# A change to a kernel

A Trainium2 kernel in raw Bass. Each change is traced through the code before it is run; then its result is given, and at the end why.

## The inputs

The reference program's inputs, by name, type and shape:

~~~text
x: float32 [2, 64, 96, 96]
L0_conv_n1_g: float32 [64]
L0_conv_n1_b: float32 [64]
L0_conv_w3: float32 [64, 1, 3, 3]
L0_conv_b3: float32 [64]
L0_conv_w5: float32 [64, 1, 5, 5]
L0_conv_b5: float32 [64]
L0_conv_w7: float32 [64, 1, 7, 7]
L0_conv_b7: float32 [64]
L0_conv_gate_w: float32 [64, 64]
L0_conv_gate_b: float32 [64]
L0_conv_proj_w: float32 [64, 64]
L0_conv_proj_b: float32 [64]
L0_conv_n2_g: float32 [64]
L0_conv_n2_b: float32 [64]
L0_conv_q_w: float32 [64, 64]
L0_conv_q_b: float32 [64]
L0_conv_k_w: float32 [64, 64]
L0_conv_k_b: float32 [64]
L0_conv_v_w: float32 [64, 64]
L0_conv_v_b: float32 [64]
~~~

## The kernel

This version passes the check below. Parts that the changes do not touch are left out, as marked.

~~~python
from contextlib import ExitStack
import numpy as np
import concourse.bass as bass
from concourse import mybir
F32 = mybir.dt.float32
F16 = mybir.dt.float16
ALU = mybir.AluOpType
ACT = mybir.ActivationFunctionType
AX = mybir.AxisListType
RMAX = bass.bass_isa.ReduceOp.max
B, C, H, W = 2, 64, 96, 96
P = 128
N = H * W
# ... lines 14 to 16 left out
CH = 512
HCH = CH // 2
NCH = NHALF // CH
NBLK = N // CH
NPAIR = N // (2 * P)
NQT = CH // P
NVIS = NQT * NCH
GP = 4
NG = NPAIR // GP
NSLOT = 12
H_ACT, H_DVE = 2, 3
KW = 7
PAD = KW // 2
# ... lines 30 to 34 left out
GROUPS, COLS = 4, 4
NK = C // GROUPS
NSET = NK // COLS
WN = WINDOWS * W
TAP_COLS = NK * KW
BAND_ROWS = 4
# ... lines 41 to 51 stand in the diff
ROUNDING = 1.0 + 2.0 ** -10
ONE = 2.0 ** 14
M_ROW = 1.0 / (ONE * 64)
def program(nc, x, x_rows, conv_w, per_row, per_channel, matrices, matrices_t, out):
    with ExitStack() as ctx:
        def sb(name, shape, dt=F32):
            return ctx.enter_context(nc.sbuf_tensor(name, shape, dt))
        def sem(name):
            return ctx.enter_context(nc.semaphore(name))
        def flat(t):
            return t.rearrange("p a b -> p (a b)")
        f_dram = nc.dram_tensor("f_scratch", (B, C, N), F32, kind="Internal").ap()
        ident = sb("ident", [P, P])
        ident16 = sb("ident16", [P, P], F16)
        ones = sb("ones", [P, P])
# ... lines 67 to 70 left out
        core = sb("core", [P, P])
# ... lines 72 to 79 left out
        N_XR, N_BANDS = B * NK * WINDOWS * XW, TAP_COLS * WROWS
        N_E, N_Q = NSLOT * 2 * CH, NHALF
        arena = sb("arena", [P, N_E + 2 * N_Q + NHALF])
        xr = arena[:, 0:N_XR].rearrange("p (b k w x) -> p b k w x", b=B, k=NK, w=WINDOWS)
        bands = arena[:, N_XR:N_XR + N_BANDS].rearrange("p (m r) -> p m r", r=WROWS)
        E = arena[:, 0:N_E].rearrange("p (t s c) -> p t s c", s=NSLOT, t=2)
# ... lines 86 to 90 left out
        N_QS = 2 * 3 * CH // 2
        QS = arena2[:, 0:N_QS].bitcast(F16).rearrange("p (s k c) -> p s k c", s=2, k=3)
        accA = arena2[:, N_QS:N_QS + 2 * CH].rearrange("p (s c) -> p s c", s=2)
        accB = arena2[:, N_QS + 2 * CH:N_QS + 3 * CH]
# ... lines 95 to 105 left out
        aff1 = sb("aff1", [P, B, 2, NK])
        aff = sb("aff", [P, 2])
        spread = sb("spread", [P, 2])
        reach = sb("reach", [P, 2])
        mean_abs = sb("mean_abs", [P, 1])
        grec = sb("grec", [P, 1])
# ... lines 112 to 127 stand in the diff
        V = vals[:].rearrange("p (t h c) -> p t h c", h=2, c=C)
        T = E[:, 0, 0:4, :]
        gs = E[:, 1, 0:4, :]
        QH, QL, KH, KL = QQ[:, 0, :], QQ[:, 1, :], KK[:, 0, :], KK[:, 1, :]
        ps = ctx.enter_context(nc.psum_tensor("ps", [P, 8, CH], F32))
        S_BANK, MX_BANK, ACC_BANK = 0, 4, 6
        SUM_BANK = MX_BANK
        GS_PAIRS = 4
        STAT_BANK = 3
# ... lines 137 to 141 left out
        xr_in = [[sem(f"xr_in{b}{q}") for q in range(NSET)] for b in range(B)]
# ... lines 143 to 164 left out
        norm_done = sem("norm_done")
# ... lines 166 to 173 left out
        proj_ready = sem("proj_ready")
        x1_ready = sem("x1_ready")
# ... lines 176 to 188 left out
        v_out = sem("v_out")
        mx_ready = sem("mx_ready")
        mx_free = sem("mx_free")
# ... lines 192 to 198 stand in the diff
        pv_free = sem("pv_free")
        adda_free = sem("adda_free")
        addb_free = sem("addb_free")
        accb_out = sem("accb_out")
        dumped = [sem("dumped0"), sem("dumped1")]
        sum_ready = sem("sum_ready")
# ... lines 205 to 214 stand in the diff
        QK_CHUNKS = [(0, 0)] + [(1, c) for c in range(NCH)] + [(0, c) for c in range(1, NCH)]
        ITEMS = QK_CHUNKS + [(2, g) for g in range(NCH)]
        LOOK = 3
        LATE = 2
        ITEM_BANK = (2, 3, 6)
# ... lines 220 to 226 left out
        def blk(b, j):
            return NBLK * b + j
        def slot_of(par, p):
            return (NPAIR * par + p) % NSLOT
        def is_seeded(b, p):
            return b in SEEDED and p % 2 == 1 and p >= 3
        SEEDS = sum(is_seeded(SEEDED[0], p) for p in range(NPAIR))
        def seeds_before(b, j, p):
# ... lines 235 to 242 stand in the diff
            def load_x(b):
                for h in (0, 1):
                    sp.dma_start(xs[C * h:C * h + C, :], x[b, :, h * NHALF:(h + 1) * NHALF]).then_inc(x_ready, 16)
            def load_rows(b):
                for q in range(NSET):
                    at = slice(COLS * q, COLS * q + COLS)
                    sp.dma_start(xr[:, b, at, :, :], x_rows[b, :, at, :, :]).then_inc(xr_in[b][q], 16)
# ... lines 250 to 257 left out
            def get_convolved(b, q):
                for half in (0, 1):
                    sp.dma_start(f[C * half + q:C * half + C:NSET, :], f_dram[b, q:C:NSET, half * NHALF:(half + 1) * NHALF]
# ... lines 261 to 269 left out
            for h in (0, 1):
                at = slice(C * h, C * h + C)
                sp.dma_start(wT[at, :, at], matrices_t[:, :, :]).then_inc(mat_in, 16)
                sp.dma_start(wnat[at, :, at], matrices[:, :, :]).then_inc(nat_in, 16)
# ... lines 274 to 304 left out
            def attend(b, i, par, store, queries=True, max_queries=True):
# ... lines 306 to 309 left out
                if queries:
                    if not (b == 0 and par == 0 and isinstance(i, int) and i == 0):
                        sp.wait_ge(s_ready, NPAIR * n)
# ... lines 313 to 316 left out
                if not (b == 0 and isinstance(i, int) and i == 0):
                    sp.wait_ge(o_ready, n)
                for h in (1, 0):
                    sp.dma_start(xst[C * h:C * h + C, par, :], x1[C * par:C * par + C, bass.ds(here + h * HCH, HCH)]
                                 ).then_inc(xst_ready[par], 16)
                if store:
                    store_out(b, i - 1, before, par)
            def store_out(b, i, at, par):
                sp.wait_ge(o_ready, blk(b, 2 * i + par) + 2)
# ... lines 326 to 328 left out
            for b in range(B):
# ... lines 330 to 347 left out
                store_out(b, NCH - 1, (NCH - 1) * CH, 0)
                store_out(b, NCH - 1, (NCH - 1) * CH, 1)
            for par in (0, 1):
                sp.wait_ge(o_stored[par], 32 * (B * NBLK // 2 + 1))
        @block.gpsimd
        def _(pool):
            band = shifts[0:K_ROWS, :, :]
            nc.gpsimd.memset(band, 0.0).then_inc(pool_step, 1)
            nc.gpsimd.memset(ident[:], 0.0).then_inc(pool_step, 1)
            nc.gpsimd.memset(ones[:], 1.0).then_inc(const_ready, 1)
            nc.gpsimd.memset(flat(wT[:]), 0.0).then_inc(const_ready, 1)
            nc.gpsimd.memset(flat(wnat), 0.0).then_inc(const_ready, 1)
# ... lines 360 to 370 left out
            nc.gpsimd.affine_select(out=ident[:], in_=ident[:], compare_op=ALU.not_equal, fill=1.0, base=0,
                                    pattern=[[-1, P]], channel_multiplier=1).then_inc(const_ready, 1)
            nc.gpsimd.memset(one16[:], ONE).then_inc(const_ready, 1)
            nc.gpsimd.sem_inc(adda_free, NSLOT)
# ... lines 375 to 377 left out
            for k in range(NSET):
                for e, w in enumerate((0, WINDOWS - 1)):
                    pool.wait_ge(rows_scaled, NK + COLS * (k + 1))
                    at = xr[:, 1, COLS * k:COLS * k + COLS, w, PAD:PAD + W]
                    nc.gpsimd.tensor_tensor(at, at, edges[:, e:e + 1].unsqueeze(2).to_broadcast([P, COLS, W]), ALU.mult
                                            ).then_inc(xr_ready, 1)
            def add_a(n, p):
                e = E[:, 0, slot_of(n % 2, p), :]
                pool.wait_ge(e_ready, NPAIR * n + p + 2)
                pool.wait_ge(adda_free, NSLOT + NPAIR * n + p)
# ... lines 388 to 432 stand in the diff
                    at = f[:, c * CH:(c + 1) * CH]
                    nc.gpsimd.tensor_tensor(at, at, gs[:, c % 3, :], ALU.mult).then_inc(fg_ready, 1)
                pool.wait_ge(spread_ready, b + 1)
                nc.gpsimd.partition_all_reduce(reach[:], spread[:], P, RMAX).then_inc(reach_ready, 1)
                for c, (which, chunk) in enumerate(QK_CHUNKS):
                    n = 2 * NCH * b + c
                    cols = slice(chunk * CH, (chunk + 1) * CH)
                    hi, lo = ((QH, QL), (KH, KL))[which]
                    pool.wait_ge(t_ready, n + 1)
                    pool.wait_ge(hi_ready, n + 1)
                    nc.gpsimd.tensor_tensor(lo[:, cols], T[:, c % 4, :], hi[:, cols], ALU.subtract).then_inc(lo_ready, 1)
# ... lines 444 to 450 stand in the diff
            def exponentials(n, p):
                m = NPAIR * n + p
                buf = p % 2
                act.wait_ge(s_ready, m + 1)
                act.wait_ge(pv_free, m + 1)
                act.wait_ge(adda_free, m + 1)
                if m >= NSLOT:
                    was, q = divmod(m - NSLOT, NPAIR)
                    b, j = divmod(was, NBLK)
                    if j < LASTS:
                        act.wait_ge(dumped[q // 2 % 2], dumps_before(b, j, q // 2) + 16)
                    else:
                        act.wait_ge(addb_free, NPAIR * b + q + 1)
                nc.scalar.activation(E[:, :, slot_of(n % 2, p), :],
                                     ps[:, S_BANK + 2 * buf:S_BANK + 2 * buf + 2, :],
                                     ACT.Exp, scale=bnd[:, 6:7]).then_inc(e_ready, 1)
# ... lines 467 to 483 stand in the diff
                    act.wait_ge(mb_ready, n)
                nc.scalar.activation(negm[:], m4[:].unsqueeze(2).to_broadcast([P, NQT, P]), ACT.Copy, scale=-M_ROW
                                     ).then_inc(nm_ready, 1)
            def place_maxima(n):
                act.wait_ge(mb_ready, n + 1)
# ... lines 489 to 498 stand in the diff
                    exponentials(n, p)
                    if p == ROW_SUMS + 3 and j:
                        copy_row_sums(n - 1, S_BANK)
                    if p + 2 < NPAIR and is_seeded(b, p + 2):
# ... lines 503 to 510 stand in the diff
                        place_maxima(n + 1)
            def root(n):
                act.wait_ge(var_ready, n + 1)
                nc.scalar.activation(var[:, 1:2], var[:, 0:1], ACT.Sqrt).then_inc(root_ready, 1)
            def scale_rows(b, k):
                at = xr[:, b, k, :, PAD:PAD + W]
                nc.scalar.activation(at, at, ACT.Identity, bias=aff1[:, b, 1, k:k + 1], scale=aff1[:, b, 0, k:k + 1]
                                     ).then_inc(rows_scaled, 1)
            def take_bands(i):
                act.wait_ge(bands_ps, i + 1)
                nc.scalar.activation(bands[:, :, BAND_ROWS * i:BAND_ROWS * i + BAND_ROWS].rearrange("p m r -> p r m"),
                                     ps[:, i, 0:BAND_ROWS * TAP_COLS].rearrange("p (r m) -> p r m", r=BAND_ROWS), ACT.Copy
# ... lines 523 to 525 left out
            for b in range(B):
# ... lines 527 to 530 left out
            for b in range(B):
                if b:
                    act.wait_ge(adda_free, NSLOT + pair0(b, 0) - GS_PAIRS)
                    act.wait_ge(addb_free, NPAIR * b - GS_PAIRS)
                for c in range(NCH):
                    n = NCH * b + c
                    act.wait_ge(gate_ready, n + 1)
                    if c >= 3:
                        act.wait_ge(fg_ready, n - 2)
                    nc.scalar.activation(gs[:, c % 3, :], ps[:, c % 2, :], ACT.Sigmoid,
# ... lines 541 to 549 stand in the diff
                    act.wait_ge(f_out[BESIDE % 2], 16 * COLS * (BESIDE // 2))
                    nc.scalar.activation(evac[:, BESIDE % 2, :, :], ps[:, 4:8, 0:WN], ACT.Copy).then_inc(conv_out, 1)
                act.wait_ge(x1_spread, b + 1)
                nc.scalar.activation(spread[:, 1:2], spread[:, 1:2], ACT.Sqrt).then_inc(spread_ready, 1)
                root(B + b)
                act.wait_ge(aff_ready, B + b + 1)
                for c in range(H_ACT):
                    nc.scalar.activation(f[:, c * CH:(c + 1) * CH], x1[:, c * CH:(c + 1) * CH], ACT.Identity, bias=aff[:, 1:2],
                                         scale=aff[:, 0:1]).then_inc(h_act, 1)
                act.wait_ge(scale_ready, b + 1)
                for i, (which, chunk) in enumerate(ITEMS):
                    bank = ITEM_BANK[i % 3]
                    if i == len(ITEMS) - 1:
                        widen_maxima(blk(b, 0))
                    if which == 2:
                        act.wait_ge(v_ps, NCH * b + chunk + 1)
                        nc.scalar.activation(vals[:, chunk * CH:(chunk + 1) * CH], ps[:, bank, :], ACT.Copy).then_inc(v_out, 1)
                    else:
# ... lines 568 to 572 left out
                        nc.scalar.activation((QH, KH)[which][:, chunk * CH:(chunk + 1) * CH], ps[:, bank, :], ACT.Identity,
                                             bias=plus, scale=by).then_inc(hi_ready, 1)
                        nc.scalar.activation(T[:, i % 4, :], ps[:, bank, :], ACT.Identity,
                                             bias=plus, scale=by).then_inc(t_ready, 1)
                place_maxima(blk(b, 0))
                for j in range(NBLK):
# ... lines 579 to 585 stand in the diff
            def chain(ins):
                steps[0] += 1
                ins.then_inc(dve_step, 1)
                dve.wait_ge(dve_step, steps[0])
            dve.sem_inc(o_ready, 1)
            dve.sem_inc(mx_free, 1)
            def row_masks():
                chain(nc.vector.tensor_reduce(fold[:], ident[:].rearrange("p (g i) -> p i g", g=GROUPS), AX.X, ALU.add))
                nc.vector.tensor_reduce(edges[:, 0:1], fold[:, 0:PAD], AX.X, ALU.add)
                nc.vector.tensor_reduce(edges[:, 1:2], fold[:, WROWS + PAD:WIN], AX.X, ALU.add)
                chain(nc.vector.tensor_reduce(edges[:, 2:3], fold[:, PAD:PAD + WROWS], AX.X, ALU.add))
                chain(nc.vector.tensor_scalar(edges[:, 0:2], edges[:, 0:2], -1.0, 1.0, ALU.mult, ALU.add))
                nc.vector.tensor_scalar(core[:], ones[:], edges[:, 2:3], None, ALU.mult).then_inc(core_ready, 1)
            def joint_kernel():
                dve.wait_ge(cw_in, 16)
                r = slice(0, K_ROWS)
                chain(nc.vector.tensor_tensor(wsum[r, :], wraw[r, 0, :], wraw[r, 1, :], ALU.add))
                nc.vector.tensor_tensor(wsum[r, :], wsum[r, :], wraw[r, 2, :], ALU.add).then_inc(wsum_ready, 1)
            def weight_norms():
                dve.wait_ge(nat_in, 32)
                dve.wait_ge(prm_in, 16)
                for k in (0, 1):
                    nc.vector.tensor_reduce(wstat[:, k:k + 1], wnat[:, k, :], AX.X, ALU.add,
# ... lines 609 to 614 left out
            def moments(n, share, gamma=None):
                bank = STAT1_BANK[n] if n < B else STAT_BANK
                dve.wait_ge(st_ps, 2 * n + 1)
                chain(nc.vector.tensor_scalar(tot[:], ps[:, bank, 0:2], share, None, ALU.mult))
                chain(nc.vector.tensor_tensor(dev[:, 0:1], mv[:, 0:1], tot[:, 0:1], ALU.subtract))
                nc.vector.tensor_tensor(dev[:, 1:2], dev[:, 0:1], dev[:, 0:1], ALU.mult).then_inc(st_in, 1)
                nc.vector.tensor_reduce(mean_abs[:], tot[:, 0:1], AX.X, ALU.max, apply_absolute_value=True)
                chain(nc.vector.tensor_scalar(tot[:, 0:1], tot[:, 0:1], -1.0, None, ALU.mult))
                dve.wait_ge(st_ps, 2 * n + 2)
                chain(nc.vector.scalar_tensor_tensor(out=tot[:, 1:2], in0=ps[:, bank, 2:3], scalar=share,
                                                     in1=tot[:, 1:2], op0=ALU.mult, op1=ALU.add))
                nc.vector.tensor_scalar(var[:, 0:1], tot[:, 1:2], EPS, None, ALU.add).then_inc(var_ready, 1)
                dve.wait_ge(root_ready, n + 1)
                chain(nc.vector.reciprocal(tot[:, 1:2], var[:, 1:2]))
# ... lines 629 to 636 left out
            def norm(n, gamma, beta):
                moments(n, 1.0 / P, gamma)
                nc.vector.scalar_tensor_tensor(out=aff[:, 1:2], in0=aff[:, 0:1], scalar=tot[:, 0:1], in1=prm[:, beta:beta + 1],
                                               op0=ALU.mult, op1=ALU.add).then_inc(aff_ready, 1)
            def row_stats(b):
# ... lines 642 to 646 left out
                nc.vector.bn_aggr(mv[:], flat(bn1[:])).then_inc(st_in, 1)
            def row_norm(b):
                dve.wait_ge(rowp_in, 16)
                moments(b, 1.0 / H)
                chain(nc.vector.tensor_scalar(aff1[:, b, 0, :], rowp[:, 0, :], tot[:, 1:2], None, ALU.mult))
                nc.vector.scalar_tensor_tensor(out=aff1[:, b, 1, :], in0=aff1[:, b, 0, :], scalar=tot[:, 0:1],
                                               in1=rowp[:, 1, :], op0=ALU.mult, op1=ALU.add).then_inc(aff_ready, 1)
            def mask_rows(k):
                dve.wait_ge(rows_scaled, COLS * (k + 1))
                for e, w in enumerate((0, WINDOWS - 1)):
                    at = xr[:, 0, COLS * k:COLS * k + COLS, w, PAD:PAD + W]
                    nc.vector.tensor_scalar(at, at, edges[:, e:e + 1], None, ALU.mult).then_inc(xr_ready, 1)
            def take_convolved(s):
# ... lines 660 to 662 left out
                nc.vector.tensor_copy(evac[:, s % 2, :, :], ps[:, conv_bank(s):conv_bank(s) + 4, 0:WN]).then_inc(conv_out, 1)
            def reduce_max(m, v, bank=MX_BANK):
# ... lines 665 to 667 left out
                nc.vector.reduce_max(flat(mxp[:])[:, v:v + 1], flat(ps[:, bank:bank + 2, :]), AX.X).then_inc(mx_free, 1)
# ... lines 669 to 673 left out
            def add_b(b, n, p):
                e = E[:, 1, slot_of(n % 2, p), :]
                dve.wait_ge(e_ready, NPAIR * n + p + 2)
                if p == 1:
                    nc.vector.tensor_tensor(ps[:, SUM_BANK, :], E[:, 1, slot_of(n % 2, 0), :], e, ALU.add).then_inc(addb_free, 2)
# ... lines 679 to 698 stand in the diff
                    dve.wait_ge(norm_done, n)
                at = slice(k * HCH // RECS, (k + 1) * HCH // RECS)
                nc.vector.reciprocal(rec[:, at], rsum[:, at]).then_inc(rec_ready, 1)
# ... lines 702 to 717 stand in the diff
                dve.wait_ge(norm_done, n + 1)
                dve.wait_ge(xst_ready[j % 2], done + 32)
                dve.wait_ge(o_stored[j % 2], done + 32)
                nc.vector.scalar_tensor_tensor(out=ot[:, j % 2, :], in0=pvt[:], scalar=prm[:, VB:VB + 1],
# ... lines 722 to 729 stand in the diff
                            if j:
                                reduce_max(NVIS * (n + 1) + AHEAD + p, AHEAD + p)
                            else:
                                v = p + p // 8
                                reduce_max(NVIS * (n + 1) + v, v)
# ... lines 735 to 760 stand in the diff
                mask_rows(k)
            row_stats(1)
            take_convolved(0)
            row_norm(1)
            nc.vector.tensor_copy(ident16[:], ident[:]).then_inc(const_ready, 1)
# ... lines 766 to 768 left out
            for b in range(B):
                def x1_stats(c):
                    dve.wait_ge(x1_ready, NCH * b + c + 1)
                    at = x1[:, c * CH:(c + 1) * CH]
                    nc.vector.bn_stats(bn[:, c, :], at).then_inc(bn_done, 1)
                for c in range(NCH):
                    n = NCH * b + c
                    dve.wait_ge(proj_ready, n + 1)
                    if c == 0:
                        dve.wait_ge(x_ready, 32 * (b + 1))
                    at = x1[:, c * CH:(c + 1) * CH]
                    nc.vector.scalar_tensor_tensor(out=at, in0=ps[:, PROJ_BANK + c % 2, :], scalar=prm[:, PB:PB + 1],
                                                   in1=xs[:, c * CH:(c + 1) * CH], op0=ALU.add,
                                                   op1=ALU.add).then_inc(x1_ready, 1)
                    if c:
# ... lines 784 to 798 stand in the diff
                nc.vector.tensor_reduce(spread[:, 1:2], flat(bn[:])[:, 2:NCH * 6:3], AX.X, ALU.max).then_inc(x1_spread, 1)
                norm(B + b, G2, B2)
                def normalize_x1(first, last):
                    at = slice(first * CH, last * CH)
                    nc.vector.tensor_scalar(f[:, at], x1[:, at], aff[:, 0:1], aff[:, 1:2], ALU.mult, ALU.add).then_inc(h_dve, 1)
                dve.wait_ge(aff_ready, B + b + 1)
# ... lines 805 to 807 left out
                chain(nc.vector.scalar_tensor_tensor(out=bnd[:, 0:1], in0=reach[:, 0:1], scalar=mean_abs[:], in1=reach[:, 1:2],
                                                     op0=ALU.add, op1=ALU.add))
                chain(nc.vector.scalar_tensor_tensor(out=bnd[:, 0:1], in0=bnd[:, 0:1], scalar=tot[:, 1:2], in1=wmax[:, 4:5],
                                                     op0=ALU.mult, op1=ALU.mult))
                chain(nc.vector.tensor_tensor(bnd[:, 1:2], bnd[:, 0:1], wmax[:, 5:6], ALU.add))
                chain(nc.vector.scalar_tensor_tensor(out=bnd[:, 2:4], in0=wmax[:, 0:2], scalar=bnd[:, 1:2],
                                                     in1=wmax[:, 2:4], op0=ALU.mult, op1=ALU.add))
                chain(nc.vector.tensor_scalar(bnd[:, 2:4], bnd[:, 2:4], 1e-12, ROUNDING / QK_TOP, ALU.max, ALU.mult))
                chain(nc.vector.reciprocal(bnd[:, 4:6], bnd[:, 2:4]))
                nc.vector.tensor_tensor(bnd[:, 7:9], bnd[:, 4:6], prm[:, QB:QB + 2], ALU.mult).then_inc(scale_ready, 1)
                chain(nc.vector.tensor_tensor(bnd[:, 6:7], bnd[:, 2:3], bnd[:, 3:4], ALU.mult))
                chain(nc.vector.tensor_scalar(bnd[:, 6:7], bnd[:, 6:7], C ** -0.5, None, ALU.mult))
# ... lines 820 to 822 left out
                for c in range(NVIS):
                    kc, qt = divmod(c, NQT)
                    reduce_max(NVIS * blk(b, 0) + c, NCH * qt + kc, FIRST_MX[c % 2])
                maxima(blk(b, 0))
                for j in range(NBLK):
# ... lines 828 to 838 stand in the diff
            pe.sem_inc(pv_free, NSLOT)
            def stats(n, of, bank=STAT_BANK, between=None):
                pe.wait_ge(st_in, n + 1)
                nc.tensor.matmul(ps[:, bank, 0:2], of[:], mv[:], start=True, stop=True).then_inc(st_ps, 1)
# ... lines 843 to 845 left out
                nc.tensor.matmul(ps[:, bank, 2:3], of[:], dev[:, 1:2], start=True, stop=True).then_inc(st_ps, 1)
            def scores(par, p, peers, seeds=None):
                if peers is not None:
                    pe.wait_ge(e_ready, peers + 1)
                keys = slice(p * P, (p + 1) * P)
                terms = ((KH[:, keys], 0), (KL[:, keys], 0), (KH[:, keys], 1), (one16[:], 2))
                if seeds is not None:
                    pe.wait_ge(seeded, seeds)
                    terms = terms[:3]
                for k, (of, part) in enumerate(terms):
                    for t in (0, 1):
                        rows = slice(C * t, C * t + C)
                        for h in (0, 1):
                            cols = slice(C * h, C * h + C)
                            a = nc.tensor.matmul(ps[cols, S_BANK + 2 * (p % 2) + t, :], of[rows, cols], QS[rows, par, part, :],
# ... lines 861 to 863 left out
            def weigh(par, p, n):
                pe.wait_ge(e_ready, n + 2)
                for t in (0, 1):
                    for r in (0, 1):
                        rows = slice(C * r, C * r + C)
                        a = nc.tensor.matmul(ps[C * t:C * t + C, ACC_BANK + r, :], V[rows, p, t, :],
                                             E[rows, t, slot_of(par, p), :], start=(p == 0), stop=(p == NPAIR - 1),
                                             skip_group_check=True)
                a.then_inc(pv_free, 1)
            def max_scores(half, qt, kc, m, bank=MX_BANK):
                for t in (0, 1):
                    rows = slice(C * t, C * t + C)
                    for h in (0, 1):
                        a = nc.tensor.matmul(ps[C * h:C * h + C, bank + t, :], QM[rows, half, qt * P + C * h:qt * P + C * h + C],
                                             KH[rows, kc * CH:(kc + 1) * CH], start=True, stop=True)
                a.then_inc(mx_ready, 1)
            def spread_maxima(n):
                pe.wait_ge(nm_ready, n + 1)
                for q in range(NQT):
                    for h in (0, 1):
                        a = nc.tensor.matmul(ps[C * h:C * h + C, S_BANK, q * P:(q + 1) * P], negm[:, q, 0:C], ident16[:],
# ... lines 885 to 905 stand in the diff
                n0 = pair0(b, j)
                staged = (b * NCH + i + par + 1) * 64
                max_staged = (b * NCH + i + par + 1) * 32
                ahead_staged = (b * NCH + i + 2) * 32
                def visit(p):
                    if p < NPAIR - AHEAD:
# ... lines 912 to 915 left out
                    elif looks == 2:
                        v = p - (NPAIR - AHEAD)
                        pe.wait_ge(mx_free, NVIS * (n + 2) + v + 1)
                        max_scores(par, v // NCH, v % NCH, NVIS * (n + 2) + v)
                for p in range(0, NPAIR, 2):
                    if p == 0 and looks:
                        pe.wait_ge(qm_in[1 - par], max_staged)
                    if p == NPAIR - AHEAD and looks == 2:
                        pe.wait_ge(qm_in[par], ahead_staged)
                    visit(p)
                    if p + 2 < NPAIR:
                        if p == ROW_SUMS + 2 and not first:
                            pe.wait_ge(rs_copied, n)
                        scores(par, p + 2, n0 + p + 1)
                        scores(par, p + 3, n0 + p + 2, seeds_before(b, j, p + 4) if is_seeded(b, p + 3) else None)
                    elif looks:
                        pe.wait_ge(m_ready, n + 2)
# ... lines 933 to 936 left out
                    if p == 0 and not first:
                        pe.wait_ge(acc_free, n)
# ... lines 939 to 945 stand in the diff
                    if first and looks and p < NPAIR - AHEAD and p % 8 == 6:
                        v = p + 1 + p // 8 + 1
# ... lines 948 to 952 left out
            for i in range(BAND_GROUPS):
                for k in range(BAND_ROWS):
                    for g in range(GROUPS):
                        a = nc.tensor.matmul(ps[GRP * g:GRP * g + GRP, i, k * TAP_COLS:(k + 1) * TAP_COLS],
# ... lines 957 to 959 left out
            for bank in (BAND_GROUPS, BAND_GROUPS + 1):
                nc.tensor.matmul(ps[:, bank, 0:GROUPS * TAP_COLS], shifts[0:K_ROWS, 0:P // GRP, :].rearrange("p r i -> p (r i)"),
# ... lines 962 to 965 left out
            def convolve(b, q, taps=range(KW)):
# ... lines 967 to 971 left out
                for dx in taps:
                    for g in range(GROUPS):
                        rows = slice(GRP * g, GRP * g + GRP)
                        for h in range(COLS):
                            k = COLS * q + h
                            a = nc.tensor.matmul(
                                ps[GRP * h:GRP * h + WROWS, conv_bank(s) + g, 0:WN].rearrange("p (w x) -> p w x", x=W),
# ... lines 979 to 987 left out
            convolve(0, 2)
            convolve(0, 3)
# ... lines 990 to 995 stand in the diff
                if b:
                    pe.wait_ge(e_ready, pair0(b, 0) + 1)
                def gate(c):
# ... lines 999 to 1001 left out
                    nc.tensor.matmul(ps[:, c % 2, :], wT[:, WG, :], f[:, c * CH:(c + 1) * CH], start=True,
                                     stop=True).then_inc(gate_ready, 1)
# ... lines 1004 to 1015 stand in the diff
                    nc.tensor.matmul(ps[:, PROJ_BANK + c % 2, :], wT[:, WP, :], f[:, c * CH:(c + 1) * CH], start=True,
                                     stop=True).then_inc(proj_ready, 1)
                    if b == 0 and c < KW:
                        convolve(1, NSET - 2, (c,))
                if b == 0:
                    convolve(1, NSET - 1, range(0, 3))
                    stats(2 * (B + b), ones, between=lambda: convolve(1, NSET - 1, (3,)))
                    convolve(1, NSET - 1, range(4, KW))
                else:
                    stats(2 * (B + b), ones)
                def block0_maxima(c):
                    kc, qt = divmod(c, NQT)
                    if c == 0:
                        pe.wait_ge(qm_in[0], 32 * (NCH * b + 1))
                    if qt == 0:
                        pe.wait_ge(hi_ready, 2 * NCH * b + kc + 2)
# ... lines 1032 to 1038 stand in the diff
                    if i >= 3:
                        if ITEMS[i - 3][0] == 2:
                            pe.wait_ge(v_out, NCH * b + ITEMS[i - 3][1] + 1)
                        else:
                            pe.wait_ge(t_ready, 2 * NCH * b + i - 2)
                    bank = ITEM_BANK[i % 3]
                    if which == 2:
                        for q in range(NQT):
                            t = NQT * chunk + q
                            a = nc.tensor.matmul(ps[:, bank, q * P:(q + 1) * P], f[:, t * P:(t + 1) * P], wT[:, WV, :],
                                                 start=True, stop=True)
                        a.then_inc(v_ps, 1)
                    else:
# ... lines 1052 to 1055 left out
                        nc.tensor.matmul(ps[:, bank, :], wT[:, WQ + which, :], f[:, chunk * CH:(chunk + 1) * CH], start=True,
# ... lines 1057 to 1059 left out
                spread_maxima(blk(b, 0))
                pe.wait_ge(qs_in[0], 64 * (NCH * b + 1))
                pe.wait_ge(v_out, NCH * (b + 1))
                pe.wait_ge(m_ready, blk(b, 0) + 1)
# ... lines 1064 to 1073 left out
            row_sums_of_parts(B * NBLK - 1, MX_BANK + 1)
# ... lines 1075 to 1090 left out
        to = first - (WROWS * w - PAD)
# ... lines 1092 to 1114 left out
~~~

## The check

Each version is built for the chip and then run in the instruction-level simulator with its race detector on. The run must end, and the outputs must be finite and agree with the reference within bounds. A version can fail by a data race, a semaphore race, a deadlock, NaN or inf, wrong values, a read of memory that it has not written, or a refusal by the build. The simulator fills memory that was never written with NaN and refuses most reads of bytes that still belong to an earlier tile.

## Change 1, to the kernel above

~~~diff
--- before.py
+++ after.py
@@ -41,11 +41,11 @@
 BAND_GROUPS = WROWS // BAND_ROWS
 K_ROWS = KW + 1
 AHEAD = 4
-ROW_SUMS = 12
+ROW_SUMS = 18
 LASTS = NBLK - 1
-DUMP_AFTER = (8, 9, 11, 12, 14, 15, 17, 18, 20, 21, 23, 25, 27, 29, 31, 33, 35, 35)
-NDUMP = len(DUMP_AFTER)
-DUMPS_SUMMED = 6
+NDUMP = NPAIR // 2
+FOLD_AFTER = (5, 8, 11)
+NFOLD = len(FOLD_AFTER)
 RECS = 8
 SEEDED = (0, 1)
 QK_TOP = 2.0 ** 14
@@ -112,16 +112,16 @@
         bnd = sb("bnd", [P, 10])
         one16 = sb("one16", [P, P], F16)
         QM = sb("QM", [P, 2, CH], F16)
-        mseed = sb("mseed", [P, 2, CH])
         mxp = sb("mxp", [P, NQT, NCH])
         m4 = sb("m4", [P, NQT])
         negm = sb("negm", [P, NQT, P], F16)
         accS = sb("accS", [P, CH])
-        accD = sb("accD", [P, 2, 2 * CH])
+        accD = sb("accD", [P, 2, 2, 2 * CH])
         pvc = sb("pvc", [P, 2, HCH])
-        pvx = sb("pvx", [P, HCH])
         pvt = sb("pvt", [P, HCH])
-        rsum = sb("rsum", [P, HCH])
+        fin = sb("fin", [P, 2, HCH])
+        rsum, pvs = fin[:, 0, :], fin[:, 1, :]
+        twice = sb("twice", [P, C])
         rec = sb("rec", [P, HCH])
         xst = sb("xst", [P, 2, HCH])
         ot = sb("ot", [P, 2, HCH])
@@ -192,7 +192,6 @@
         nm_ready = sem("nm_ready")
         mb_ready = sem("mb_ready")
         m_ready = sem("m_ready")
-        mseed_ready = sem("mseed_ready")
         seeded = sem("seeded")
         s_ready = sem("s_ready")
         e_ready = sem("e_ready")
@@ -205,10 +204,10 @@
         rs_ready = sem("rs_ready")
         rs_copied = sem("rs_copied")
         rec_ready = sem("rec_ready")
-        pv_summed = sem("pv_summed")
+        folded = sem("folded")
         acc_copied = sem("acc_copied")
         acc_free = sem("acc_free")
-        pv_turned = sem("pv_turned")
+        twice_ready = sem("twice_ready")
         xst_ready = [sem("xst_ready0"), sem("xst_ready1")]
         o_ready = sem("o_ready")
         o_stored = [sem("o_stored0"), sem("o_stored1")]
@@ -235,8 +234,12 @@
             return SEEDS * (NBLK * SEEDED.index(b) + j) + sum(is_seeded(b, q) for q in range(p))
         def pair0(b, j):
             return NPAIR * blk(b, j)
+        def dumped_block(b, j):
+            return LASTS * b + j
         def dumps_before(b, j, g):
-            return 16 * (NDUMP // 2 * (LASTS * b + j) + g // 2)
+            return 16 * (NDUMP // 2 * dumped_block(b, j) + g // 2)
+        def folds_before(d, i):
+            return 16 * (NFOLD * d + i)
         block = ctx.enter_context(nc.Block())
         @block.sync
         def _(sp):
@@ -388,45 +391,57 @@
                 nc.gpsimd.tensor_tensor(accA[:, n % 2, :], accA[:, n % 2, :], e, ALU.add).then_inc(adda_free, 1)
             def first_a(n):
                 pool.wait_ge(e_ready, NPAIR * n + 3)
+                if n >= 2:
+                    pool.wait_ge(rs_ready, n - 1)
                 nc.gpsimd.tensor_tensor(accA[:, n % 2, :], E[:, 0, slot_of(n % 2, 0), :], E[:, 0, slot_of(n % 2, 1), :],
                                         ALU.add).then_inc(adda_free, 2)
             def dump(b, j, g):
-                n, k = blk(b, j), g % 2
+                n, k, d = blk(b, j), g % 2, dumped_block(b, j)
                 at = slot_of(n % 2, 2 * g)
                 pool.wait_ge(e_ready, NPAIR * n + 2 * g + 3)
                 if g >= 2:
                     pool.wait_ge(dumped[k], dumps_before(b, j, g))
-                    pool.dma_start(accD[:, k, :], E[:, 1, at:at + 2, :].rearrange("p s c -> p (s c)"), accum_op=ALU.add
+                    pool.dma_start(accD[:, d % 2, k, :], E[:, 1, at:at + 2, :].rearrange("p s c -> p (s c)"), accum_op=ALU.add
                                    ).then_inc(dumped[k], 16)
                 else:
-                    if n:
-                        pool.wait_ge(accb_out, n)
-                    pool.dma_start(accD[:, k, :], E[:, 1, at:at + 2, :].rearrange("p s c -> p (s c)")).then_inc(dumped[k], 16)
-            def total(n):
+                    if d:
+                        pool.wait_ge(dumped[k], dumps_before(b, j, g))
+                    if d >= 2:
+                        pool.wait_ge(folded, folds_before(d - 1, 0))
+                    pool.dma_start(accD[:, d % 2, k, :], E[:, 1, at:at + 2, :].rearrange("p s c -> p (s c)")
+                                   ).then_inc(dumped[k], 16)
+            def fold_dumps(b, j, i):
+                n, d = blk(b, j), dumped_block(b, j)
+                if i == 0:
+                    for k in (0, 1):
+                        pool.wait_ge(dumped[k], dumps_before(b, j + 1, 0))
+                    pool.dma_start(accD[:, d % 2, 0, :], accD[:, d % 2, 1, :], accum_op=ALU.add).then_inc(folded, 16)
+                else:
+                    pool.wait_ge(folded, folds_before(d, i))
+                    pool.wait_ge(adda_free, NSLOT + NPAIR * (n + 1))
+                    pool.dma_start(accA[:, n % 2, :], accD[:, d % 2, 0, (i - 1) * CH:i * CH], accum_op=ALU.add
+                                   ).then_inc(folded, 16)
+            def total(b):
+                n = blk(b, LASTS)
                 pool.wait_ge(adda_free, NSLOT + NPAIR * (n + 1))
-                pool.wait_ge(accb_out, n + 1)
-                if n:
-                    pool.wait_ge(rs_ready, n)
+                pool.wait_ge(accb_out, b + 1)
                 nc.gpsimd.tensor_tensor(accS[:], accA[:, n % 2, :], accB[:], ALU.add).then_inc(sum_ready, 1)
-            def fill_source(n):
-                pool.wait_ge(m_ready, n + 1)
-                nc.gpsimd.tensor_scalar(mseed[:, n % 2, :], QS[:, n % 2, 2, :], ONE * C, None, ALU.mult).then_inc(mseed_ready, 1)
+            def normalize(n):
+                pool.wait_ge(rec_ready, RECS * (n + 1))
+                pool.wait_ge(o_ready, n + 1)
+                nc.gpsimd.tensor_tensor(pvt[:], pvs, rec[:], ALU.mult).then_inc(norm_done, 1)
             def attend(b, j):
                 n = blk(b, j)
-                fill_source(n)
                 first_a(n)
-                for p in range(2, NPAIR):
-                    add_a(n, p)
-                    if j < LASTS:
-                        for g in range(NDUMP):
-                            if DUMP_AFTER[g] == p:
-                                dump(b, j, g)
-                    if j and p == DUMPS_SUMMED + 2:
-                        total(n - 1)
-                    if j and p == 33:
-                        pool.wait_ge(rec_ready, RECS * n)
-                        pool.wait_ge(pv_summed, 2 * n)
-                        nc.gpsimd.tensor_tensor(pvt[:], pvt[:], rec[:], ALU.mult).then_inc(norm_done, 1)
+                for p in range(1, NPAIR):
+                    if p > 1:
+                        add_a(n, p)
+                    if j < LASTS and p % 2:
+                        dump(b, j, p // 2)
+                    if j and p in FOLD_AFTER:
+                        fold_dumps(b, j - 1, FOLD_AFTER.index(p))
+                    if j and p == 31:
+                        normalize(n - 1)
             for b in range(B):
                 for c in range(NCH):
                     pool.wait_ge(sig_ready, NCH * b + c + 1)
@@ -444,7 +459,7 @@
                 for j in range(NBLK):
                     attend(b, j)
                 if b + 1 < B:
-                    total(blk(b, NBLK - 1))
+                    total(b)
         @block.scalar
         def _(act):
             act.sem_inc(e_ready, 1)
@@ -467,17 +482,14 @@
             def move_pv(n):
                 act.wait_ge(pv_free, NSLOT + NPAIR * (n + 1))
                 if n:
-                    act.wait_ge(pv_summed, 2 * n)
+                    act.wait_ge(rs_ready, n)
                 nc.scalar.activation(flat(pvc[:]), ps[:, ACC_BANK, :], ACT.Copy).then_inc(acc_copied, 1)
-            def turn_pv(n):
-                act.wait_ge(acc_free, n + 1)
-                for h in (0, 1):
-                    nc.scalar.activation(pvx[C * h:C * h + C, :], pvc[C - C * h:2 * C - C * h, h, :], ACT.Copy).then_inc(pv_turned, 1)
             def copy_row_sums(n, bank):
                 act.wait_ge(rs_ready, n + 1)
                 if n:
                     act.wait_ge(rec_ready, RECS * n)
-                nc.scalar.activation(rsum[:], ps[:, bank, 0:HCH], ACT.Copy).then_inc(rs_copied, 1)
+                    act.wait_ge(norm_done, n)
+                nc.scalar.activation(flat(fin[:]), ps[:, bank, :], ACT.Copy).then_inc(rs_copied, 1)
             def widen_maxima(n):
                 act.wait_ge(m4_done, n + 1)
                 if n:
@@ -489,10 +501,10 @@
                 nc.scalar.activation(QS[:, n % 2, 2, :], ps[:, S_BANK, :], ACT.Copy).then_inc(m_ready, 1)
             def seed(b, j, p):
                 n = blk(b, j)
-                act.wait_ge(mseed_ready, n + 1)
+                act.wait_ge(m_ready, n + 1)
                 act.wait_ge(e_ready, NPAIR * n + p)
-                nc.scalar.activation(ps[:, S_BANK + 2:S_BANK + 4, :], mseed[:, n % 2, :].unsqueeze(1).to_broadcast([P, 2, CH]), ACT.Copy
-                                     ).then_inc(seeded, 1)
+                nc.scalar.activation(ps[:, S_BANK + 2:S_BANK + 4, :], QS[:, n % 2, 2, :].unsqueeze(1).to_broadcast([P, 2, CH]), ACT.Copy,
+                                     scale=ONE * C).then_inc(seeded, 1)
             def attend(b, j):
                 n = blk(b, j)
                 for p in range(NPAIR):
@@ -503,8 +515,6 @@
                         seed(b, j, p + 2)
                     if p == 1 and j:
                         move_pv(n - 1)
-                    if p == 4 and j:
-                        turn_pv(n - 1)
                     if p == NPAIR - 3 and j + 1 < NBLK:
                         widen_maxima(n + 1)
                     if p == NPAIR - 1 and j + 1 < NBLK:
@@ -541,9 +551,7 @@
                                          bias=prm[:, GB:GB + 1]).then_inc(sig_ready, 1)
                     if b and c == 1:
                         move_pv(blk(b, 0) - 1)
-                    if b and c == 4:
-                        turn_pv(blk(b, 0) - 1)
-                    if b and c == 3:
+                    if b and c == 6:
                         copy_row_sums(blk(b, 0) - 1, MX_BANK + 1)
                 if b == 0:
                     act.wait_ge(conv_ps, BESIDE + 1)
@@ -579,7 +587,6 @@
                     attend(b, j)
                 if b + 1 == B:
                     move_pv(blk(b, NBLK - 1))
-                    turn_pv(blk(b, NBLK - 1))
         @block.vector
         def _(dve):
             steps = [0]
@@ -679,20 +686,12 @@
                 else:
                     dve.wait_ge(addb_free, NPAIR * b + p)
                     nc.vector.tensor_tensor(ps[:, SUM_BANK, :], ps[:, SUM_BANK, :], e, ALU.add).then_inc(addb_free, 1)
-            def sum_dumps(b, j):
-                n = blk(b, j)
-                for k in (0, 1):
-                    dve.wait_ge(dumped[k], dumps_before(b, j + 1, 0))
-                chain(nc.vector.tensor_tensor(accD[:, 0, :], accD[:, 0, :], accD[:, 1, :], ALU.add))
-                if n:
-                    dve.wait_ge(sum_ready, n)
-                nc.vector.tensor_tensor(accB[:], accD[:, 0, 0:CH], accD[:, 0, CH:2 * CH], ALU.add).then_inc(accb_out, 1)
-            def sums_out(b, n):
+            def sums_out(b):
                 dve.wait_ge(addb_free, NPAIR * (b + 1))
-                if n:
-                    dve.wait_ge(sum_ready, n)
+                if b:
+                    dve.wait_ge(sum_ready, b)
                 nc.vector.tensor_copy(accB[:], ps[:, SUM_BANK, :]).then_inc(accb_out, 1)
-                dve.wait_ge(accb_out, n + 1)
+                dve.wait_ge(accb_out, b + 1)
             def reciprocals(n, k):
                 dve.wait_ge(rs_copied, n + 1)
                 if n:
@@ -702,16 +701,10 @@
             def add_pv(n):
                 dve.wait_ge(acc_copied, n + 1)
                 nc.vector.tensor_tensor(flat(pvc[:]), ps[:, ACC_BANK + 1, :], flat(pvc[:]), ALU.add).then_inc(acc_free, 1)
-            def sum_pv(n):
-                dve.wait_ge(pv_turned, 2 * (n + 1))
-                dve.wait_ge(o_ready, n + 1)
-                for h in (0, 1):
-                    at = slice(C * h, C * h + C)
-                    nc.vector.tensor_tensor(pvt[at, :], pvc[at, h, :], pvx[at, :], ALU.add).then_inc(pv_summed, 1)
             def normalize(n):
                 dve.wait_ge(rec_ready, RECS * (n + 1))
-                dve.wait_ge(pv_summed, 2 * (n + 1))
-                nc.vector.tensor_tensor(pvt[:], pvt[:], rec[:], ALU.mult).then_inc(norm_done, 1)
+                dve.wait_ge(o_ready, n + 1)
+                nc.vector.tensor_tensor(pvt[:], pvs, rec[:], ALU.mult).then_inc(norm_done, 1)
             def write_out(b, j):
                 n = blk(b, j)
                 done = (b * (NBLK // 2) + j // 2) * 32
@@ -722,8 +715,6 @@
                                                in1=xst[:, j % 2, :], op0=ALU.add, op1=ALU.add).then_inc(o_ready, 1)
             def attend(b, j):
                 n = blk(b, j)
-                if j:
-                    add_pv(n - 1)
                 for p in range(NPAIR):
                     if p < NPAIR - AHEAD:
                         if j + 1 < NBLK:
@@ -735,26 +726,25 @@
                     elif j + 2 < NBLK:
                         v = p - (NPAIR - AHEAD)
                         reduce_max(NVIS * (n + 2) + v, v)
+                    if j and p == 0:
+                        add_pv(n - 1)
                     if j == LASTS and p + 1 < NPAIR:
                         add_b(b, n, p + 1)
-                    if j and p == 10:
-                        sum_pv(n - 1)
-                    if j and p == DUMPS_SUMMED:
-                        sum_dumps(b, j - 1)
                     if j == 0 and p < NPAIR - AHEAD and p % 8 == 7:
                         reduce_max(NVIS * (n + 1) + p + p // 8 + 1, p + p // 8 + 1)
                     if p == NPAIR - AHEAD - 1 and j + 1 < NBLK:
                         maxima(n + 1)
                     if j:
-                        if ROW_SUMS + 5 <= p < ROW_SUMS + 5 + 2 * RECS and p % 2:
-                            reciprocals(n - 1, (p - ROW_SUMS - 5) // 2)
+                        if ROW_SUMS + 5 <= p < ROW_SUMS + 5 + RECS:
+                            reciprocals(n - 1, p - ROW_SUMS - 5)
                         if p == 35:
                             write_out(b, j - 1)
                 if j == LASTS:
-                    sums_out(b, n)
+                    sums_out(b)
             joint_kernel()
             dve.wait_ge(const_ready, 4)
             row_masks()
+            nc.vector.tensor_tensor(twice[:], ident[:, 0:C], ident[:, C:P], ALU.add).then_inc(twice_ready, 1)
             row_stats(0)
             row_norm(0)
             for k in range(NSET):
@@ -784,15 +774,14 @@
                         x1_stats(c - 1)
                     if b and c == 2:
                         add_pv(blk(b, 0) - 1)
-                    if b and c in (4, 5):
-                        for k in range(RECS // 2 * (c - 4), RECS // 2 * (c - 3)):
+                    if b and c in (6, 7):
+                        for k in range(RECS // 2 * (c - 6), RECS // 2 * (c - 5)):
                             reciprocals(blk(b, 0) - 1, k)
-                    if b and c == 6:
-                        sum_pv(blk(b, 0) - 1)
+                    if b and c == 8:
                         normalize(blk(b, 0) - 1)
-                    if b and c == 7:
-                        write_out(b - 1, NBLK - 1)
                 x1_stats(NCH - 1)
+                if b:
+                    write_out(b - 1, NBLK - 1)
                 dve.wait_ge(bn_done, NCH * (b + 1))
                 nc.vector.bn_aggr(mv[:], flat(bn[:])).then_inc(st_in, 1)
                 nc.vector.tensor_reduce(spread[:, 0:1], flat(bn[:])[:, 1:NCH * 6:3], AX.X, ALU.max, apply_absolute_value=True)
@@ -828,11 +817,12 @@
                     attend(b, j)
             n = blk(B - 1, NBLK - 1)
             add_pv(n)
-            sum_pv(n)
             dve.wait_ge(rs_ready, n + 1)
             dve.wait_ge(norm_done, n)
             nc.vector.reciprocal(rec[:], ps[:, MX_BANK + 1, 0:HCH]).then_inc(rec_ready, RECS)
-            normalize(n)
+            dve.wait_ge(rec_ready, RECS * (n + 1))
+            dve.wait_ge(o_ready, n + 1)
+            nc.vector.tensor_tensor(pvt[:], ps[:, MX_BANK + 1, HCH:CH], rec[:], ALU.mult).then_inc(norm_done, 1)
             write_out(B - 1, NBLK - 1)
         @block.tensor
         def _(pe):
@@ -885,21 +875,32 @@
                                              start=True, stop=True)
                 a.then_inc(mb_ready, 1)
             def row_sums_of_parts(n, bank):
-                pe.wait_ge(accb_out, n + 1)
+                pe.wait_ge(accb_out, B)
                 for h in (0, 1):
                     nc.tensor.matmul(ps[C * h:C * h + C, bank, 0:HCH], ones[:, 0:C],
                                      accB[:, h * HCH:(h + 1) * HCH], start=True, stop=False)
                 pe.wait_ge(adda_free, NSLOT + NPAIR * (n + 1))
                 for h in (0, 1):
-                    a = nc.tensor.matmul(ps[C * h:C * h + C, bank, 0:HCH], ones[:, 0:C],
-                                         accA[:, n % 2, h * HCH:(h + 1) * HCH], start=False, stop=True)
+                    nc.tensor.matmul(ps[C * h:C * h + C, bank, 0:HCH], ones[:, 0:C],
+                                     accA[:, n % 2, h * HCH:(h + 1) * HCH], start=False, stop=True)
+                value_sums(n, bank)
+            def value_sums(n, bank):
+                pe.wait_ge(acc_free, n + 1)
+                for h in (0, 1):
+                    a = nc.tensor.matmul(ps[C * h:C * h + C, bank, HCH:CH], twice[:], pvc[:, h, :], start=True, stop=True)
                 a.then_inc(rs_ready, 1)
-            def row_sums(n, bank):
-                pe.wait_ge(sum_ready, n + 1)
+            def row_sums(b, j, bank):
+                n = blk(b, j)
+                if j < LASTS:
+                    pe.wait_ge(folded, folds_before(dumped_block(b, j) + 1, 0))
+                    sums = accA[:, n % 2, :]
+                else:
+                    pe.wait_ge(sum_ready, b + 1)
+                    sums = accS[:]
                 for h in (0, 1):
-                    a = nc.tensor.matmul(ps[C * h:C * h + C, bank, 0:HCH], ones[:, 0:C],
-                                         accS[:, h * HCH:(h + 1) * HCH], start=True, stop=True)
-                a.then_inc(rs_ready, 1)
+                    nc.tensor.matmul(ps[C * h:C * h + C, bank, 0:HCH], ones[:, 0:C],
+                                     sums[:, h * HCH:(h + 1) * HCH], start=True, stop=True)
+                value_sums(n, bank)
             def attend(b, i, par, first=False, looks=2):
                 j = 2 * i + par
                 n = blk(b, j)
@@ -939,7 +940,7 @@
                     weigh(par, p, n0 + p)
                     if p == ROW_SUMS and not first:
                         pe.wait_ge(e_ready, n0 + p + 4)
-                        row_sums(n - 1, S_BANK)
+                        row_sums(b, j - 1, S_BANK)
                     if p == NPAIR - 4 and looks:
                         pe.wait_ge(e_ready, n0 + p + 4)
                         spread_maxima(n + 1)
@@ -990,6 +991,7 @@
             convolve(1, 0)
             convolve(1, 1)
             pe.wait_ge(conv_out, BESIDE)
+            pe.wait_ge(twice_ready, 1)
             pe.wait_ge(mat_in, 32)
             pe.wait_ge(const_ready, 6)
             for b in range(B):
@@ -1004,12 +1006,12 @@
                 pe.wait_ge(f_in, 16 * 2 * NSET * (b + 1))
                 gate(0)
                 gate(1)
-                if b:
-                    row_sums(blk(b, 0) - 1, MX_BANK + 1)
                 for c in range(NCH):
                     n = NCH * b + c
                     if c + 2 < NCH:
                         gate(c + 2)
+                    if b and c == 4:
+                        row_sums(b - 1, LASTS, MX_BANK + 1)
                     pe.wait_ge(fg_ready, n + 1)
                     if c >= 2:
                         pe.wait_ge(x1_ready, n - 1)
@@ -1032,7 +1034,8 @@
                     if c >= 2:
                         pe.wait_ge(mx_free, NVIS * blk(b, 0) + c)
                     max_scores(0, qt, kc, NVIS * blk(b, 0) + c, FIRST_MX[c % 2])
-                pe.wait_ge(o_ready, NBLK * b + 1)
+                if b:
+                    pe.wait_ge(rs_copied, NBLK * b)
                 for i, (which, chunk) in enumerate(ITEMS):
                     if i == 2 and b == 0:
                         pe.wait_ge(conv_out, 2 * NSET)
~~~

### Trace

1. Hunks in diff order.
 - Constants: `ROW_SUMS` 12 to 18; one dump per two pairs (`NDUMP` = 18); `FOLD_AFTER = (5, 8, 11)`.
 - Buffers: `mseed`, `pvx` go; `accD` gains a block parity; `fin` holds `rsum` and `pvs`; `twice` is new.
 - Semaphores: `mseed_ready`, `pv_summed`, `pv_turned` go; `folded`, `twice_ready` come.
 - Pool: dumps by parity, folds by accumulating DMA, `total(b)`, `normalize`.
 - ScalarE: `turn_pv` goes, `copy_row_sums` copies a whole bank, `seed` reads `QS`.
 - VectorE: `sum_dumps`, `sum_pv` go; `add_pv` moves; for b=1 `write_out(b - 1, NBLK - 1)` moves from c == 7 to after the chunk loop; the tail reads bank 5.
 - TensorE: `value_sums`, `row_sums(b, j, bank)`, row sums moved to c == 4, and the `o_ready` wait before the items becomes `rs_copied`.

2. Numbers: NHALF=4608, NCH=9, NBLK=18, NPAIR=36, LASTS=17, RECS=8. Dump g runs at p=2g+1 and waits `e_ready` 36n+2g+3, which pair 2g+1 reaches. The slot is 2g mod 12, so `at:at+2` stays inside 12. Dump g≥2 waits for 16(9d+g//2), so increments of one `dumped[k]` never overlap. At d≥1, g<2 waits 144d, the whole previous block. ScalarE's slot wait for `dumps_before(b, j, q // 2) + 16` still names the dump holding that pair.

3. Can a dump overwrite an `accD` half still being folded? Block d waits `folds_before(d - 1, 0)` = 48(d-1), all folds of d-2, the last user of that parity. At d=2 that is 48. At b=1, j=0, d=17 it is 768, which covers d=15. This closes.

4. Can two increments of `folded` be in flight together? Folds 1 and 2 wait for the one before. Fold 0 of d follows dumps of d+1 that waited for all folds of d-1, except at j=17, which has no dumps. There `first_a(17)` waits `rs_ready` 16, and the row sums of block 15 waited `folded` 768. The count is ordered there too.

5. Is `accA` safe? Folds 1 and 2 wait `adda_free` 12+36(n+1), every add of their block (2+34=36). `first_a(n)` for n≥2 waits `rs_ready` n-1, hence the read of n-2 by TensorE (for block 17 by Pool's `total(0)`, whose `sum_ready` 1 the row sums waited for). At n=19 the row sums of block 17 are the 18th. Accumulates into the same bytes wait on `folded`, which answers the Trainium skill's DMA warning that nothing holds the bytes during an accumulate.

6. Does the later row sum block a score bank? At p=18 TensorE waits `e_ready` n0+22, so pair 20 has left banks 0 and 1. Pair 22 is scored at p=20, after `rs_copied` n. ScalarE copies at p=21. Seeds touch banks 2 and 3 only. For progress, ScalarE's pair 20 needs the Pool add of pair 8 and the dump at p=9; the fold at p=8 waits only for DMA and earlier adds. `normalize` at p=31 needs reciprocals issued at p=23 to 30, and adds through 31 have already freed slots. No cycle appears.

7. Is the value sum right? `twice[p, c]` adds `ident` columns c and C+c, so output row C·h+c is `pvc[c, h] + pvc[C+c, h]`, the sum formerly made with `pvx`. The groups in columns 0:256 are finished before `start=True` on 256:512. By the Trainium skill's PSUM page that clears bits and leaves data. `twice` is written after `const_ready` 4 (`ones`, `wT`, `wnat`, `ident`), and TensorE waits `twice_ready`.

8. Reuse of `pvc` and `fin`: `move_pv(n)` waits `rs_ready` n, and those sums waited `acc_free`. `copy_row_sums(n)` waits `rec_ready` 8n and `norm_done` n, so both halves were read. `add_pv` at p=0 follows a reduction whose scores TensorE issues before its own `acc_free` wait, so it does not deadlock. `seed` reads fp16 `QS` on the same in-order engine after `m_ready`, and `scale=ONE * C` makes the old product.

9. Projection phase at b=1: ScalarE moves at c=1 and VectorE adds at c=2. TensorE sums at c=4 with `sum_ready` 1 and `acc_free` 18, ScalarE copies at c=6 and VectorE inverts at c=6,7. Each needs only earlier chunks. `rs_copied` 18 frees bank 5 before the items, while `acc_free` covers banks 6 and 7. FIRST_MX is left out.

10. The moved `write_out` also carried a wait, `dve.wait_ge(xst_ready[j % 2], done + 32)`. For block 17, `done` = 8·32 = 256, so it waits `xst_ready[1]` 288, the two final DMAs of batch 0 into `xst[:, 1, :]`. What do they read? `x1[C * par:C * par + C, bass.ds(here + h * HCH, HCH)]`. The line defining `here` is left out, but `store_out(b, NCH - 1, (NCH - 1) * CH, 0)` gives the same block indexing, so i=8 starts at 4096. The two DMAs read partitions 64 to 127, columns 4096 to 4607 of `x1`.

11. Who next writes those bytes? At b=1, c=8, VectorE writes `at = x1[:, c * CH:(c + 1) * CH]`, columns 4096 to 4607 on all partitions. Before the change `write_out` came at c == 7, so its `xst_ready[1]` wait preceded that write. Now the order is x1 write at c=8, `normalize`, `x1_stats(NCH - 1)`, and only then `write_out` with the wait.

12. Does another chain close it? `write_out(0, 16)` waits `xst_ready[0]`, the other parity. `write_out(0, 15)` waits 256 on `xst_ready[1]`, the previous transfer. SP starts block 17's transfers after `o_ready` 17, which orders their start and not their end. The write waits `proj_ready` and earlier `x_ready`, neither raised by those DMAs. `o_ready` 18 comes from writing block 16. `store_out` for block 17 waits `o_ready` 19, later still. The DMA page of the Trainium skill says completion is not FIFO per issuing engine, so a later SP load finishing proves nothing about these. No printed wait on `xst_ready` lies between; SP lines 306–309, 313–316 and 330–347 are left out.

13. Remaining places: the tail waits `rs_ready` 36 before reading bank 5, with one PSUM input per instruction. `row_sums_of_parts` waits `accb_out` 2. Buffer growth is 8192+1024+256-4096-1024 = 4352 bytes; the total cannot be formed.

14. Folds, banks, counts and progress close. The one open access is the write of `x1` chunk 8 at b=1 against the read by block 17's `xst` DMAs. In time the transfers probably end long before, so values would stay right, but no printed wait orders the pair and the race detector judges order. The forecast is a data race, with the unseen SP lines as the main doubt.

Verdict before the run: it fails with a data race (chance of passing: 27 in 100).

### Result

The version failed with a data race.

~~~text
RaceCondition: Single-core race (core 0)
WRITE(arena) without proper synchronization with prior op READ(arena) that updates xst_ready1 to 272, but this WRITE only waited on xst_ready1 >= 256. The prior op is SDMA packets on HWDGE queue of SP (qSPDynamicHW) engines 0,1,2,3,4,5,6,7,8,9,10,11,12,13,14,15 (#239 on engine 0).
Prior Instruction I-314 :  SP DMACopy wait:S[o_ready]>=17 out=[dt.float32@xst_set+33024:[[512, 64], [1, 256]]] in=[dt.float32@arena_set+1697024:[[26112, 64], [1, 256]]] queue=qSPDynamicHW mode=Copy oob_is_err=True cce_op=AluOpType.bypass single_packet=False ant_dge_precooked=False  update:S[xst_ready1]+=16
Current Instruction I-18101 : DVE TensorScalarPtr wait:S[proj_ready]>=18 out=[dt.float32@arena_set+25600:[[26112, 128], [1, 512]]] in=[dt.float32@ps_set+1024:[[4096, 128], [1, 512]], dt.float32@prm_set+3:[[7, 128], [1, 1]], dt.float32@xs_set+4096:[[4608, 128], [1, 512]]] op0=AluOpType.add reverse0=False op1=AluOpType.add reverse1=False apply_transpose=False is_tensor_scalar_addr=False is_scalar_tensor_tensor=True is_tensor_tensor_scan=False negate_second_output=False  update:S[x1_ready]++1
~~~

## Trying a fix

Steps 10 to 12 hold the fault. I-314 is the first of block 17's two `xst` reads (`o_ready` >= 17, `xst_ready1` to 272); I-18101 is the chunk 8 write (`proj_ready` >= 18), which has only `xst_ready1` >= 256. The repair must supply 288 before that write; `normalize` can then keep its later place.

~~~diff
--- before.py
+++ after.py
@@ -767,4 +767,6 @@
                     if c == 0:
                         dve.wait_ge(x_ready, 32 * (b + 1))
+                    if b and c == NCH - 1:
+                        dve.wait_ge(xst_ready[1], 32 * (NBLK // 2) * b)
                     at = x1[:, c * CH:(c + 1) * CH]
                     nc.vector.scalar_tensor_tensor(out=at, in0=ps[:, PROJ_BANK + c % 2, :], scalar=prm[:, PB:PB + 1],
~~~

At b=1 the added count is 32·9·1 = 288, both halves of block 17's transfer, so the `x1` write follows both reads. The DMAs wait only for `o_ready` 17, raised in batch 0, and the kernel before the change waited for the same count at c == 7, so a deadlock is unlikely. No buffer grows. The remaining risk is a second race or a space fault that this first error hid. Chance of passing: 81 in 100.

The patched version passed the check.

The patched version passes, so the wait for 288 cures the fault: both DMAs of block 17 have read `x1` before chunk 8 is overwritten, and no second fault shows. It was not run on a chip. The try's "The DMAs wait only for `o_ready` 17" is too strong. The message prints that wait for the first DMA, but SP must also pass in order the waits that stand before it, such as the one on `s_ready`, and some SP lines are left out. The later places of `normalize` and `write_out` stay. Given up is any overlap of that one write, and of VectorE's work behind it, with those two DMAs. The printed lines show no other place to mend.

## Why change 1 failed

An engine's write must be ordered after the read of the same bytes by a DMA on SP's queue, by a wait for the full count that the DMA raises, or that a later DMA which used every ring of it raises, or by a chain that contains such a wait. The message shows that chunk 8's write had none of these. In the passing kernel `write_out(b - 1, NBLK - 1)` stood at c == 7, so VectorE met the wait inside it before it wrote chunk 8.

On a chip nothing printed orders the pair either, and the Trainium skill gives only the completion semaphore as order. The transfer has all of block 17 to finish, so damage looks unlikely but is not excluded; not run.

The trace in hindsight. The forecast was right, by the real cause, and steps 10 to 12 decided it. Step 9's "Each needs only earlier chunks" is false, and harmlessly: VectorE's reciprocals at c = 6 wait for `rs_copied` 18, which ScalarE raises at the same c = 6; that copy waits for nothing later than TensorE's c = 4, so no cycle arises. Step 12's "so a later SP load finishing proves nothing about these" is too strong. Within one ring a later packet's write comes after an earlier packet's read, so a later load that used every ring of the two transfers would, once finished, show that their reads were done. The message shows that no such load ordered this write, so the conclusion stands. The result settles step 10's guess at `here` (columns 4096 to 4607; the named DMA is the h = 1 half) and step 12's doubt about left-out SP lines: none ordered this pair. Step 8's order of scores before `acc_free` and step 9's `FIRST_MX` rest partly on left-out lines; the passing run of the patched version reports no fault there.

To carry over. When a change moves a call later on one engine, list the semaphore waits inside it. Then check each access that used to follow those waits and now comes before them, on that engine or on one that it signals, against the memory that the awaited work reads or writes. Where they conflict and no other chain orders them, the wait must stay before the access, even if the call moves.
